# DLRM forward pass: embedding lookups, pairwise dot products, top MLP

A Trainium2 kernel in raw Bass, and a series of changes to it. Each change is traced through the code, then its result is given.

The kernel looks up 26 embedding tables for 512 samples, takes all pairwise dot products of the 27 feature vectors and runs a three-layer MLP. Fourteen small tables, taken in pairs and in passes of two or eight 128-row chunks, are looked up by matmuls: VectorE and ScalarE build one-hot matrices, ScalarE and VectorE split each table into a high and a low part, and TensorE sums both into PSUM. The other twelve tables are gathered by GpSimd DMAs into the ring `rows`, transposed by TensorE and copied into `cols`. The dot products and the MLP then run over four tiles of 128 samples, with PSUM emptied by ScalarE and VectorE. Engines are ordered only by hand-written semaphore counts, which for the passes come from prefix sums such as `CHUNKS_BEFORE`, `DVE_BEFORE` and `ACT_BEFORE`.

## The inputs

The reference program's inputs, by name, type and shape:

~~~text
r_dense_features: float32 [512, 128]
ids: int32 [512, 26]
tbl_0: float32 [125000, 128]
tbl_1: float32 [1250, 128]
tbl_2: float32 [1000, 128]
tbl_3: float32 [12500, 128]
tbl_4: float32 [1000, 128]
tbl_5: float32 [12500, 128]
tbl_6: float32 [1250, 128]
tbl_7: float32 [1000, 128]
tbl_8: float32 [1250, 128]
tbl_9: float32 [1000, 128]
tbl_10: float32 [1000, 128]
tbl_11: float32 [12500, 128]
tbl_12: float32 [1000, 128]
tbl_13: float32 [1000, 128]
tbl_14: float32 [12500, 128]
tbl_15: float32 [1000, 128]
tbl_16: float32 [1250, 128]
tbl_17: float32 [12500, 128]
tbl_18: float32 [1250, 128]
tbl_19: float32 [12500, 128]
tbl_20: float32 [1250, 128]
tbl_21: float32 [1000, 128]
tbl_22: float32 [1000, 128]
tbl_23: float32 [1000, 128]
tbl_24: float32 [1250, 128]
tbl_25: float32 [1000, 128]
W_top1: float32 [607, 512]
b_top1: float32 [512]
W_top2: float32 [512, 256]
b_top2: float32 [256]
W_top3: float32 [256, 1]
~~~

## The kernel

This version passes the check below.

~~~python
from contextlib import ExitStack
import concourse.bass as bass
import numpy as np
from concourse import mybir
F32 = mybir.dt.float32
F32R = mybir.dt.float32r
I32 = mybir.dt.int32
U32 = mybir.dt.uint32
ALU = mybir.AluOpType
ACT = mybir.ActivationFunctionType
P = 128
BATCH = 512
TILES = BATCH // P
DIM = 128
NUM_TABLES = 26
NODES = NUM_TABLES + 1
SLOTS = 32
QUAD = 32
TABLE_ROWS = [125000, 1250, 1000, 12500, 1000, 12500, 1250, 1000, 1250, 1000, 1000, 12500, 1000,
              1000, 12500, 1000, 1250, 12500, 1250, 12500, 1250, 1000, 1000, 1000, 1250, 1000]
FULL_CHUNKS = 8
ACT_CHUNK = FULL_CHUNKS - 1
LONG_CHUNKS = 2
NUM_PICKED = 14
PAIRS = NUM_PICKED // 2
SHORT_ROWS = P * FULL_CHUNKS
BY_ROWS = sorted((f for f, rows in enumerate(TABLE_ROWS) if rows <= P * (FULL_CHUNKS + LONG_CHUNKS)),
                 key=lambda f: TABLE_ROWS[f])[:NUM_PICKED]
LONG = [f for f in BY_ROWS if TABLE_ROWS[f] > SHORT_ROWS]
PICKED = LONG + [f for f in BY_ROWS if f not in LONG]
PASSES = []
for pair in range(PAIRS):
    if 2 * pair < len(LONG):
        PASSES.append((pair, SHORT_ROWS, LONG_CHUNKS, True, False))
        PASSES.append((pair, 0, FULL_CHUNKS, False, True))
    else:
        PASSES.append((pair, 0, FULL_CHUNKS, True, True))
NP = len(PASSES)
CHUNKS_OF = [n for _, _, n, _, _ in PASSES]
DVE_CHUNKS = [min(n, ACT_CHUNK) for n in CHUNKS_OF]
ACT_CHUNKS = [n - d for n, d in zip(CHUNKS_OF, DVE_CHUNKS)]
CHUNKS_BEFORE = [sum(CHUNKS_OF[:p]) for p in range(NP + 1)]
DVE_BEFORE = [sum(DVE_CHUNKS[:p]) for p in range(NP + 1)]
ACT_BEFORE = [sum(ACT_CHUNKS[:p]) for p in range(NP + 1)]
LAST_PASS = [max(p for p in range(NP) if PASSES[p][0] == pair) for pair in range(PAIRS)]
FIRST_PASS = [min(p for p in range(NP) if PASSES[p][0] == pair) for pair in range(PAIRS)]
GATHERED = [f for f in range(NUM_TABLES) if f not in PICKED]
NODE_AT = [0] + [1 + f for f in PICKED + GATHERED]
FIRST_GATHERED = 1 + NUM_PICKED
IDS_RING = 2
PASS_RING = 3
TABLE_RING = 2 * PASS_RING
GROUPS = [range(s, min(s + 4, len(GATHERED))) for s in range(0, len(GATHERED), 4)]
NG = len(GROUPS)
GATHER_RING = 3
PICK_TURNS = {NP - 3: [(0, 0)], NP - 2: [(0, 1)], NP - 1: [(0, 2), (1, 0)]}
DENSE_PASS = 2
PAUSES = {(3, 1): 1, (3, 2): 2}
LANDED = {0: [(2, 2), (3, 0)], 2: [(3, 1)]}
LO_AFTER = [[0], [1, 2]] + [[p + 1] for p in range(2, NP - 1)] + [[]]
def raw_slot(p):
    return 2 * ((p - NP) % PASS_RING)
def last_use(p, c):
    for q in range(p - 1, -1, -1):
        if c < CHUNKS_OF[q]:
            return CHUNKS_BEFORE[q] + c + 1
    return None
IN_COLUMNS = np.arange(P).reshape(2, 2, QUAD).transpose(0, 2, 1).reshape(P)
REPEATS = [0, 1, 9]
SLOT_NODE = list(range(NODES)) + REPEATS
LAYERS = [[(30, 23), (30, 19), (30, 5), (28, 1)],
          [(8, 2), (10, 7), (15, 11), (19, 15)]]
CHUNKS = 4
BIAS_QUAD, BIAS_ROW = 3, P - 1
H1, H2 = 512, 256
K1, K2 = H1 // P, H2 // P
H1_ACT = 3
PARTS = [(0, QUAD // 2), (QUAD // 2, QUAD)]
def pair_rows():
    held = {}
    for quads in LAYERS:
        for q, (rows, c0) in enumerate(quads):
            for k in range(CHUNKS):
                for r in range(rows):
                    held[QUAD * q + r, k] = (SLOT_NODE[r], c0 + k)
    at = {}
    for place, (i, c) in held.items():
        if i != c:
            at[min(i, c), max(i, c)] = place
    assert len(at) == NODES * (NODES - 1) // 2
    out = []
    for (i, c), (part, chunk) in at.items():
        a, b = sorted((NODE_AT[i], NODE_AT[c]))
        out.append((part, chunk, DIM + a * NODES - a * (a + 1) // 2 + (b - a - 1)))
    return out
def mover(t, g):
    return ["scalar", "scalar", "vector"][g] if t == 0 else ["scalar", "vector"][g % 2]
def moved_count(engine, tile, group):
    return sum(mover(t, g) == engine for t in range(tile + 1) for g in range(NG)
               if (t, g) <= (tile, group))
def pieces_of(t):
    return PARTS if t == 0 else [(0, QUAD)]
def pieces_before(t):
    return sum(len(pieces_of(u)) for u in range(t))
def build(nc, dense, ids, ids_picked, picked_tables, tables, w1, w2, last_weights, out):
    with ExitStack() as ctx:
        def sb(name, shape, dt=F32):
            return ctx.enter_context(nc.sbuf_tensor(name, shape, dt))
        def psum(name, shape):
            return ctx.enter_context(nc.psum_tensor(name, shape, F32))
        def sem(name):
            return ctx.enter_context(nc.semaphore(name))
        ids_sb = sb("ids_sb", [P, TILES, NUM_TABLES], I32)
        ids_row = sb("ids_row", [P, IDS_RING, 2, BATCH], I32)
        dense_sb = sb("dense_sb", [P, TILES, DIM])
        w2_sb = sb("w2_sb", [P, K1, H2])
        last_sb = sb("last_sb", [P, 2, K2])
        w3_sb, b2_sb = last_sb[:, 0], last_sb[:, 1]
        identity = sb("identity", [P, P])
        row_number = {0: sb("row_number", [P, FULL_CHUNKS]), SHORT_ROWS: sb("row_number_long", [P, LONG_CHUNKS])}
        minus_row = sb("minus_row", [P, FULL_CHUNKS])
        distance = sb("distance", [P, 2, BATCH])
        table_raw = sb("table_raw", [P, TABLE_RING, FULL_CHUNKS, DIM])
        table_hi = sb("table_hi", [P, 2, 2, FULL_CHUNKS, DIM], F32R)
        table_lo = sb("table_lo", [P, 2, 2, FULL_CHUNKS, DIM], F32R)
        onehot = sb("onehot", [P, FULL_CHUNKS, 2, BATCH], F32R)
        w1_slots = table_raw[:, 0:3].rearrange("p s c d -> p (s c d)")
        w1_sb = w1_slots.rearrange("p (c o) -> p c o", o=H1)
        rows = sb("rows", [P, GATHER_RING, len(GATHERED), DIM])
        dense_t = sb("dense_t", [DIM, BATCH])
        cols = sb("cols", [DIM, BATCH, SLOTS])
        z = sb("z", [P, 2, CHUNKS, P])
        h1 = sb("h1", [P, 2, K1, P])
        h2 = sb("h2", [P, 2, K2, P])
        y_sb = sb("y_sb", [1, BATCH])
        dots_ps = psum("dots_ps", [P, QUAD, 2, SLOTS])
        acc_ps = [psum("acc_ps0", [P, 512]), psum("acc_ps1", [P, 512])]
        turn_ps = [psum("turn_ps0", [P, 4, P]), psum("turn_ps1", [P, 4, P])]
        spare = [dots_ps[:, 8 * i:8 * (i + 1)].rearrange("p b e c -> p (b e c)") for i in range(2)]
        def picked_ps(pair):
            return [acc_ps[0][:], acc_ps[1][:]] if (PAIRS - 1 - pair) % 2 == 0 else spare
        def h1_ps(o):
            return acc_ps[0][:, o * P:(o + 1) * P] if o < H1_ACT else acc_ps[1][:, 0:P]
        def h2_ps(t, o):
            if t >= TILES - 2:
                return turn_ps[o][:, 0, :]
            return acc_ps[0][:, 3 * P:4 * P] if o == 0 else acc_ps[1][:, P:2 * P]
        def y_ps(t):
            return turn_ps[1][0:1, 1, :] if t >= TILES - 2 else acc_ps[1][0:1, 2 * P:3 * P]
        ids_in = sem("ids_in")
        ids_row_in = [sem(f"ids_row_in{i}") for i in range(IDS_RING)]
        dense_in = sem("dense_in")
        w1_in = sem("w1_in")
        w2_in = sem("w2_in")
        small_in = sem("small_in")
        table_in = [sem(f"table_in{i}") for i in range(TABLE_RING)]
        rows_in = [[sem(f"rows_in{t}_{g}") for g in range(NG)] for t in range(TILES)]
        ones_ready = sem("ones_ready")
        identity_ready = sem("identity_ready")
        numbers_ready = sem("numbers_ready")
        cleared = sem("cleared")
        hi_ready = sem("hi_ready")
        lo_ready = sem("lo_ready")
        onehot_ready = {"scalar": sem("onehot_ready_act"), "vector": sem("onehot_ready_dve")}
        distance_ready = sem("distance_ready")
        hi_used = sem("hi_used")
        chunk_done = sem("chunk_done")
        last_done = sem("last_done")
        picked_moved = sem("picked_moved")
        first_moved = sem("first_moved")
        rest_moved = sem("rest_moved")
        dense_turned = sem("dense_turned")
        dense_moved = sem("dense_moved")
        turned = sem("turned")
        turned_moved = {"scalar": sem("turned_moved_act"), "vector": sem("turned_moved_dve")}
        dots_done = sem("dots_done")
        under_moved = {"scalar": sem("under_moved_act"), "vector": sem("under_moved_dve")}
        z_ready = {"scalar": sem("z_ready_act"), "vector": sem("z_ready_dve")}
        w1_folded = sem("w1_folded")
        layer1_done = sem("layer1_done")
        h1_ready = {"scalar": sem("h1_ready_act"), "vector": sem("h1_ready_dve")}
        layer2_done = sem("layer2_done")
        h2_ready = {"scalar": sem("h2_ready_act"), "vector": sem("h2_ready_dve")}
        layer3_done = sem("layer3_done")
        y_moved = sem("y_moved")
        out_done = sem("out_done")
        block = ctx.enter_context(nc.Block())
        @block.sync
        def _(sp):
            def load_ids_row(pair):
                src = ids_picked[pair:pair + 1].to_broadcast([P, 2, BATCH])
                sp.dma_start(ids_row[:, pair % IDS_RING], src).then_inc(ids_row_in[pair % IDS_RING], 16)
            def load_tables(p):
                n = CHUNKS_OF[p]
                for i in range(2):
                    slot = raw_slot(p) + i
                    r0 = 2 * P * CHUNKS_BEFORE[p] + i * P * n
                    src = picked_tables[r0:r0 + P * n].rearrange("(p c) d -> p c d", c=n)
                    sp.dma_start(table_raw[:, slot, 0:n], src).then_inc(table_in[slot], 16)
            load_ids_row(0)
            load_tables(0)
            load_tables(1)
            load_ids_row(1)
            load_tables(2)
            sp.dma_start(dense_sb[:], dense).then_inc(dense_in, 16)
            sp.dma_start(w2_sb[:], w2).then_inc(w2_in, 16)
            sp.dma_start(last_sb[:], last_weights).then_inc(small_in, 16)
            for pair in range(IDS_RING, PAIRS):
                p = FIRST_PASS[pair]
                if p >= PASS_RING:
                    sp.wait_ge(lo_ready, p - PASS_RING + 1)
                    load_tables(p)
                last = LAST_PASS[pair - IDS_RING]
                sp.wait_ge(onehot_ready["vector"], DVE_BEFORE[last + 1])
                sp.wait_ge(onehot_ready["scalar"], ACT_BEFORE[last + 1])
                load_ids_row(pair)
            sp.wait_ge(lo_ready, NP - 1)
            sp.dma_start(w1_sb, w1).then_inc(w1_in, 16)
            sp.wait_ge(y_moved, TILES)
            sp.dma_start(out.rearrange("(o b) c -> o (b c)", o=1), y_sb[:]).then_inc(out_done, 16)
            sp.wait_ge(out_done, 16)
        @block.gpsimd
        def _(pool):
            nc.gpsimd.iota(row_number[0][:], pattern=[[1, FULL_CHUNKS]], base=0, channel_multiplier=FULL_CHUNKS,
                           allow_small_or_imprecise_dtypes=True).then_inc(numbers_ready, 1)
            nc.gpsimd.iota(row_number[SHORT_ROWS][:], pattern=[[1, LONG_CHUNKS]], base=SHORT_ROWS,
                           channel_multiplier=LONG_CHUNKS,
                           allow_small_or_imprecise_dtypes=True).then_inc(numbers_ready, 1)
            nc.gpsimd.iota(minus_row[:], pattern=[[-1, FULL_CHUNKS]], base=0, channel_multiplier=-FULL_CHUNKS,
                           allow_small_or_imprecise_dtypes=True).then_inc(numbers_ready, 1)
            nc.gpsimd.memset(identity[:], 1.0).then_inc(ones_ready, 1)
            pool.wait_ge(ones_ready, 1)
            nc.gpsimd.affine_select(out=identity[:], in_=identity[:], compare_op=ALU.is_equal, fill=0.0,
                                    base=0, pattern=[[-1, P]],
                                    channel_multiplier=1).then_inc(identity_ready, 1)
            pool.wait_ge(ids_in, 16)
            for t in range(TILES):
                for g, group in enumerate(GROUPS):
                    if t >= GATHER_RING:
                        pool.wait_ge(turned, (t - GATHER_RING) * NG + g + 1)
                    if (t, g) in PAUSES:
                        pool.wait_ge(dots_done, 2 * (PAUSES[t, g] + 1))
                    for n in group:
                        f = GATHERED[n]
                        index = bass.IndirectOffsetOnAxis(ap=ids_sb[:, t, f:f + 1].bitcast(U32), axis=0)
                        nc.gpsimd.indirect_dma_start(rows[:, t % GATHER_RING, n, :], None, tables[f][:, :],
                                                     index).then_inc(rows_in[t][g], 16)
        def move_turned(engine, wait_ge, copy, t, g):
            if t >= TILES or mover(t, g) != engine:
                return
            wait_ge(turned, t * NG + g + 1)
            n0, n1 = FIRST_GATHERED + GROUPS[g][0], FIRST_GATHERED + GROUPS[g][-1] + 1
            bank = turn_ps[(1 + t * NG + g) % 2]
            copy(cols[:, t * P:(t + 1) * P, n0:n1].rearrange("d b n -> d n b"),
                 bank[:, 0:n1 - n0, :]).then_inc(turned_moved[engine], 1)
        def move_columns(copy, t, s, samples, layer):
            b0, b1 = samples
            for q, (rows_of, c0) in enumerate(LAYERS[layer]):
                src = dots_ps[QUAD * s:QUAD * s + rows_of, b0:b1, s % 2, c0 - 1:c0 - 1 + CHUNKS]
                last = copy(z[QUAD * q:QUAD * q + rows_of, t % 2, :, QUAD * s + b0:QUAD * s + b1],
                            src.rearrange("i b c -> i c b"))
            return last
        def move_under(engine, wait_ge, copy, t, i, s):
            wait_ge(dots_done, 2 * t + (i + 1 if len(pieces_of(t)) == 2 else 2))
            if t >= 2:
                wait_ge(layer1_done, 2 * (t - 1))
            if t == 0:
                wait_ge(cleared, 2)
            move_columns(copy, t, s, pieces_of(t)[i], 0).then_inc(under_moved[engine], 1)
        def move_over(engine, wait_ge, copy, t, i, s):
            wait_ge(under_moved[engine], 2 * (pieces_before(t) + i) + s // 2 + 1)
            move_columns(copy, t, s, pieces_of(t)[i], 1).then_inc(z_ready[engine], 1)
        @block.scalar
        def _(act):
            act.dma_start(ids_sb[:], ids).then_inc(ids_in, 16)
            def copy(dst, src):
                return nc.scalar.activation(dst, src, ACT.Copy)
            def split_hi(p):
                n = CHUNKS_OF[p]
                if p >= 2:
                    act.wait_ge(hi_used, p - 1)
                    act.wait_ge(lo_ready, p - 1)
                for i in range(2):
                    slot = raw_slot(p) + i
                    act.wait_ge(table_in[slot], 16 * (p // PASS_RING + 1))
                    copy(table_hi[:, p % 2, i, 0:n], table_raw[:, slot, 0:n]).then_inc(hi_ready, 1)
            def measure(p):
                pair = PASSES[p][0]
                act.wait_ge(ids_row_in[pair % IDS_RING], 16 * (pair // IDS_RING + 1))
                if ACT_BEFORE[p] == 0:
                    act.wait_ge(numbers_ready, 3)
                else:
                    act.wait_ge(onehot_ready["scalar"], ACT_BEFORE[p])
                nc.scalar.activation(distance[:], ids_row[:, pair % IDS_RING], ACT.Abs,
                                     bias=minus_row[:, ACT_CHUNK:ACT_CHUNK + 1]).then_inc(distance_ready, 1)
            def finish_onehot(p):
                used = last_use(p, ACT_CHUNK)
                if used:
                    act.wait_ge(chunk_done, used)
                act.wait_ge(distance_ready, ACT_BEFORE[p + 1])
                nc.scalar.activation(onehot[:, ACT_CHUNK], distance[:], ACT.Relu, bias=1.0,
                                     scale=-1.0).then_inc(onehot_ready["scalar"], 1)
            def move_picked(pair):
                act.wait_ge(chunk_done, CHUNKS_BEFORE[LAST_PASS[pair] + 1])
                for i in range(2):
                    place = 1 + 2 * pair + i
                    src = picked_ps(pair)[i]
                    if place in REPEATS:
                        copy(cols[:, :, NODES + REPEATS.index(place)], src)
                    copy(cols[:, :, place], src).then_inc(picked_moved, 1)
            def move_group(t, g):
                move_turned("scalar", act.wait_ge, copy, t, g)
            def move_dense(part):
                turned_ps = turn_ps[0][:].rearrange("d t b -> d (t b)")
                if part == 0:
                    act.wait_ge(dense_turned, 1)
                    copy(dense_t[:].rearrange("d (h e j) -> d h e j", e=2, j=QUAD),
                         turned_ps.rearrange("d (h j e) -> d h e j", e=2, j=QUAD)).then_inc(dense_moved, 1)
                else:
                    slot = 0 if part == 1 else NODES + REPEATS.index(0)
                    copy(cols[:, :, slot], turned_ps).then_inc(dense_moved, 1)
            split_hi(0)
            measure(1)
            finish_onehot(1)
            split_hi(1)
            for p in range(1, NP):
                if p >= 2:
                    measure(p)
                if p + 1 < NP:
                    split_hi(p + 1)
                if p >= 2:
                    finish_onehot(p)
                for t, g in PICK_TURNS.get(p - 1, ()):
                    move_group(t, g)
                if PASSES[p - 1][4]:
                    move_picked(PASSES[p - 1][0])
                if p - DENSE_PASS in (1, 2, 3):
                    move_dense(p - DENSE_PASS - 1)
            for t, g in PICK_TURNS.get(NP - 1, ()):
                move_group(t, g)
            act.wait_ge(last_done, 1)
            copy(cols[:, 0:P, NUM_PICKED - 1], picked_ps(PAIRS - 1)[0][:, 0:P]).then_inc(first_moved, 1)
            copy(cols[:, P:BATCH, NUM_PICKED - 1], picked_ps(PAIRS - 1)[0][:, P:BATCH]).then_inc(rest_moved, 1)
            for g in range(NG):
                if (1, g) not in PICK_TURNS[NP - 1]:
                    move_group(1, g)
            act.wait_ge(small_in, 16)
            def evacuate(t, i, s):
                move_under("scalar", act.wait_ge, copy, t, i, s)
                move_over("scalar", act.wait_ge, copy, t, i, s)
            def activate1(t):
                act.wait_ge(layer1_done, 2 * t + 1)
                if t >= 2:
                    act.wait_ge(layer2_done, 2 * (t - 1))
                nc.scalar.activation(h1[:, t % 2, 0:H1_ACT, :].rearrange("p k b -> p (k b)"),
                                     acc_ps[0][:, 0:H1_ACT * P], ACT.Relu).then_inc(h1_ready["scalar"], 1)
            def activate2(t):
                act.wait_ge(layer2_done, 2 * t + 1)
                if t >= 2:
                    act.wait_ge(layer3_done, t - 1)
                nc.scalar.activation(h2[:, t % 2, 0, :], h2_ps(t, 0), ACT.Relu,
                                     bias=b2_sb[:, 0:1]).then_inc(h2_ready["scalar"], 1)
            for i in range(2):
                evacuate(0, i, 0)
                evacuate(0, i, 2)
            for t in range(TILES):
                move_group(t + 2, 0)
                if t + 1 < TILES:
                    evacuate(t + 1, 0, 0)
                activate1(t)
                if t == 0:
                    for g in range(2, NG):
                        move_group(t + 2, g)
                if t + 1 < TILES:
                    evacuate(t + 1, 0, 2)
                activate2(t)
                if t >= 1:
                    for g in range(2, NG):
                        move_group(t + 2, g)
        @block.vector
        def _(dve):
            copy = nc.vector.tensor_copy
            nc.vector.memset(z[0:QUAD * BIAS_QUAD], 0.0)
            nc.vector.memset(z[QUAD * BIAS_QUAD:P], 1.0).then_inc(cleared, 1)
            nc.vector.memset(cols[:, :, len(SLOT_NODE):SLOTS], 0.0).then_inc(cleared, 1)
            def make_onehot(p):
                pair, first_row = PASSES[p][0:2]
                dve.wait_ge(ids_row_in[pair % IDS_RING], 16 * (pair // IDS_RING + 1))
                for c in range(DVE_CHUNKS[p]):
                    used = last_use(p, c)
                    if used:
                        dve.wait_ge(chunk_done, used)
                    nc.vector.tensor_scalar(onehot[:, c], ids_row[:, pair % IDS_RING],
                                            row_number[first_row][:, c:c + 1], None,
                                            ALU.is_equal).then_inc(onehot_ready["vector"], 1)
            def split_lo(p):
                n = CHUNKS_OF[p]
                slot = raw_slot(p)
                dve.wait_ge(hi_ready, 2 * p + 2)
                if p >= 2:
                    dve.wait_ge(chunk_done, CHUNKS_BEFORE[p - 1])
                nc.vector.tensor_tensor(table_lo[:, p % 2, :, 0:n], table_raw[:, slot:slot + 2, 0:n],
                                        table_hi[:, p % 2, :, 0:n], ALU.subtract).then_inc(lo_ready, 1)
            def move_group(t, g):
                move_turned("vector", dve.wait_ge, copy, t, g)
            dve.wait_ge(numbers_ready, 3)
            for p in range(NP):
                make_onehot(p)
                for q in LO_AFTER[p]:
                    split_lo(q)
                for t, g in PICK_TURNS.get(p, ()):
                    move_group(t, g)
            dve.wait_ge(w1_in, 16)
            nc.vector.tensor_tensor(w1_sb[:, CHUNKS], w1_sb[:, CHUNKS], w1_sb[:, CHUNKS + 1],
                                    ALU.add).then_inc(w1_folded, 1)
            dve.wait_ge(last_done, 2)
            copy(cols[:, 0:P, NUM_PICKED], picked_ps(PAIRS - 1)[1][:, 0:P]).then_inc(first_moved, 1)
            for g in range(NG):
                if (1, g) not in PICK_TURNS[NP - 1]:
                    move_group(1, g)
            copy(cols[:, P:BATCH, NUM_PICKED], picked_ps(PAIRS - 1)[1][:, P:BATCH]).then_inc(rest_moved, 1)
            dve.wait_ge(small_in, 16)
            def under(t, i, s):
                move_under("vector", dve.wait_ge, copy, t, i, s)
            def over(t, i, s):
                move_over("vector", dve.wait_ge, copy, t, i, s)
            def activate1(t):
                dve.wait_ge(layer1_done, 2 * t + 2)
                if t >= 2:
                    dve.wait_ge(layer2_done, 2 * (t - 1))
                nc.vector.tensor_scalar(h1[:, t % 2, H1_ACT, :], h1_ps(H1_ACT), 0.0, None,
                                        ALU.max).then_inc(h1_ready["vector"], 1)
            def activate2(t):
                dve.wait_ge(layer2_done, 2 * t + 2)
                if t >= 2:
                    dve.wait_ge(layer3_done, t - 1)
                nc.vector.tensor_scalar(h2[:, t % 2, 1, :], h2_ps(t, 1), b2_sb[:, 1:2], 0.0,
                                        ALU.add, ALU.max).then_inc(h2_ready["vector"], 1)
            def move_y(t):
                dve.wait_ge(layer3_done, t + 1)
                copy(y_sb[:, t * P:(t + 1) * P], y_ps(t)).then_inc(y_moved, 1)
            for i in range(2):
                for s in (1, 3):
                    under(0, i, s)
                    over(0, i, s)
            for t in range(TILES):
                if t >= 1:
                    move_y(t - 1)
                move_group(t + 2, 1)
                if t + 1 < TILES:
                    under(t + 1, 0, 1)
                    over(t + 1, 0, 1)
                if t + 1 < TILES:
                    under(t + 1, 0, 3)
                activate1(t)
                if t + 1 < TILES:
                    over(t + 1, 0, 3)
                activate2(t)
            move_y(TILES - 1)
        @block.tensor
        def _(pe):
            def pick(p):
                pair, _, n, first, last_one = PASSES[p]
                sums = picked_ps(pair)
                pe.wait_ge(hi_ready, 2 * p + 2)
                if first and pair >= 2:
                    pe.wait_ge(picked_moved, 2 * (pair - 1))
                for c in range(n):
                    if c == ACT_CHUNK:
                        pe.wait_ge(onehot_ready["scalar"], ACT_BEFORE[p + 1])
                    else:
                        pe.wait_ge(onehot_ready["vector"], DVE_BEFORE[p] + c + 1)
                    for i in range(2):
                        last = nc.tensor.matmul(sums[i], table_hi[:, p % 2, i, c, :], onehot[:, c, i, :],
                                                start=first and c == 0, stop=False)
                last.then_inc(hi_used, 1)
                if p == DENSE_PASS:
                    turn_dense()
                for t, g in PICK_TURNS.get(p, ()):
                    turn(t, g)
                pe.wait_ge(lo_ready, p + 1)
                def low(i, c):
                    return nc.tensor.matmul(sums[i], table_lo[:, p % 2, i, c, :],
                                            onehot[:, c, i, :], start=False, stop=last_one and c == n - 1)
                if p < NP - 1:
                    for c in range(n):
                        low(0, c)
                        low(1, c).then_inc(chunk_done, 1)
                else:
                    for i in range(2):
                        for c in range(n):
                            last = low(i, c)
                        last.then_inc(last_done, 1)
            def turn_dense():
                pe.wait_ge(dense_in, 16)
                for t in range(TILES):
                    last = nc.tensor.transpose(turn_ps[0][:, t, :], dense_sb[:, t, :], identity[:])
                last.then_inc(dense_turned, 1)
            def turn(t, g):
                if t >= TILES:
                    return
                m = t * NG + g
                pe.wait_ge(rows_in[t][g], 16 * len(GROUPS[g]))
                if m == 1:
                    pe.wait_ge(dense_moved, 3)
                if m >= 2:
                    before = ((m - 2) // NG, (m - 2) % NG)
                    engine = mover(*before)
                    pe.wait_ge(turned_moved[engine], moved_count(engine, *before))
                for i, n in enumerate(GROUPS[g]):
                    last = nc.tensor.transpose(turn_ps[(1 + m) % 2][:, i, :], rows[:, t % GATHER_RING, n, :],
                                               identity[:])
                last.then_inc(turned, 1)
            def dots(t, between=None):
                if t == 0:
                    pe.wait_ge(dense_moved, 3)
                    pe.wait_ge(picked_moved, NUM_PICKED - 2)
                    pe.wait_ge(first_moved, 2)
                    pe.wait_ge(cleared, 2)
                for u, g in LANDED.get(t, ()):
                    pe.wait_ge(rows_in[u][g], 16 * len(GROUPS[g]))
                if t == 1:
                    pe.wait_ge(rest_moved, 2)
                for engine in ("scalar", "vector"):
                    pe.wait_ge(turned_moved[engine], moved_count(engine, t, NG - 1))
                for i, (b0, b1) in enumerate(PARTS):
                    for engine in ("scalar", "vector"):
                        if t == 1:
                            pe.wait_ge(z_ready[engine], 2 * (i + 1))
                        if t >= 2:
                            pe.wait_ge(z_ready[engine], 2 * pieces_before(t))
                    for b in range(b0, b1):
                        for g in range(2):
                            first = t * P + 2 * QUAD * g + 2 * b
                            two = cols[:, first:first + 2, :]
                            last = nc.tensor.matmul(dots_ps[2 * QUAD * g:2 * QUAD * (g + 1), b, :, 0:NODES - 1],
                                                    two.rearrange("d b n -> d (b n)"), two[:, :, 1:NODES],
                                                    start=True, stop=True)
                    last.then_inc(dots_done, 1)
                    if i == 0 and between:
                        between()
            def layer1_dense(t):
                if t == 0:
                    pe.wait_ge(w1_folded, 1)
                    pe.wait_ge(rest_moved, 2)
                for o in range(K1):
                    if t >= 1 and o == 0:
                        pe.wait_ge(h1_ready["scalar"], t)
                        pe.wait_ge(h2_ready["scalar"], min(t, TILES - 2))
                    if t >= 1 and o == H1_ACT:
                        pe.wait_ge(h1_ready["vector"], t)
                        pe.wait_ge(y_moved, min(t, TILES - 2))
                    nc.tensor.matmul(h1_ps(o), w1_sb[:, CHUNKS, o * P:(o + 1) * P],
                                     dense_t[:, t * P:(t + 1) * P], start=o in (0, H1_ACT), stop=False,
                                     skip_group_check=True)
            def layer1(t, blocks):
                pe.wait_ge(z_ready["scalar"], 2 * pieces_before(t + 1))
                pe.wait_ge(z_ready["vector"], 2 * pieces_before(t + 1))
                for o in blocks:
                    for c in range(CHUNKS):
                        last = nc.tensor.matmul(h1_ps(o), w1_sb[:, c, o * P:(o + 1) * P], z[:, t % 2, c, :],
                                                start=False, stop=(c == CHUNKS - 1), skip_group_check=True)
                last.then_inc(layer1_done, 1)
            def layer2(t):
                if t == 0:
                    pe.wait_ge(w2_in, 16)
                if t >= 1:
                    pe.wait_ge(y_moved, t)
                pe.wait_ge(h1_ready["scalar"], t + 1)
                for o in range(K2):
                    for k in range(K1):
                        if o == 0 and k == H1_ACT:
                            pe.wait_ge(h1_ready["vector"], t + 1)
                        last = nc.tensor.matmul(h2_ps(t, o), w2_sb[:, k, o * P:(o + 1) * P],
                                                h1[:, t % 2, k, :], start=(k == 0), stop=(k == K1 - 1))
                    last.then_inc(layer2_done, 1)
            def layer3(t):
                if t == 0:
                    pe.wait_ge(small_in, 16)
                pe.wait_ge(h2_ready["scalar"], t + 1)
                pe.wait_ge(h2_ready["vector"], t + 1)
                for k in range(K2):
                    last = nc.tensor.matmul(y_ps(t), w3_sb[:, k:k + 1], h2[:, t % 2, k, :],
                                            start=(k == 0), stop=(k == K2 - 1))
                last.then_inc(layer3_done, 1)
            pe.wait_ge(identity_ready, 1)
            for p in range(NP):
                pick(p)
            for g in range(NG):
                if (1, g) not in PICK_TURNS[NP - 1]:
                    turn(1, g)
            dots(0)
            layer1_dense(0)
            dots(1)
            turn(2, 0)
            turn(2, 1)
            layer1(0, range(H1_ACT))
            for g in range(2, NG):
                turn(2, g)
            layer1(0, (H1_ACT,))
            layer2(0)
            for t in range(1, TILES):
                if t + 1 < TILES:
                    dots(t + 1, between=lambda: layer3(t - 1))
                    turn(t + 2, 0)
                    turn(t + 2, 1)
                layer1_dense(t)
                if t + 1 == TILES:
                    layer3(t - 1)
                layer1(t, range(H1_ACT))
                layer1(t, (H1_ACT,))
                layer2(t)
                for g in range(2, NG):
                    turn(t + 2, g)
            layer3(TILES - 1)
def kernel(**inputs):
    import concourse.bacc as bacc
    from concourse.bass_utils import run_bass_kernel_spmd
    nc = bacc.Bacc("TRN2", target_bir_lowering=False, num_devices=1)
    arrays = {}
    def declare(name, a):
        a = np.ascontiguousarray(a)
        arrays[name] = a
        return nc.dram_tensor(name, a.shape, mybir.dt.from_np(a.dtype), kind="ExternalInput").ap()
    w = np.asarray(inputs["W_top1"])
    w1 = np.zeros((P, CHUNKS + 2, H1), w.dtype)
    part, chunk, row = np.array(pair_rows()).T
    w1[part, chunk] = w[row]
    w1[BIAS_ROW, 0] = inputs["b_top1"]
    w1[:, CHUNKS] = w[:DIM]
    w1[:, CHUNKS + 1] = w[-DIM:]
    order = (np.arange(TILES)[:, None] * P + IN_COLUMNS).reshape(BATCH)
    ids = np.asarray(inputs["ids"])[order]
    padded = np.zeros((2 * P * CHUNKS_BEFORE[NP], DIM), w.dtype)
    for p, (pair, first_row, n, _, _) in enumerate(PASSES):
        for i in range(2):
            part = np.asarray(inputs[f"tbl_{PICKED[2 * pair + i]}"])[first_row:first_row + P * n]
            r0 = 2 * P * CHUNKS_BEFORE[p] + i * P * n
            padded[r0:r0 + len(part)] = part
    out = nc.dram_tensor("out_y", (BATCH, 1), F32, kind="ExternalOutput").ap()
    build(nc,
          declare("dense", np.asarray(inputs["r_dense_features"])[order].reshape(TILES, P, DIM).transpose(1, 0, 2)),
          declare("ids", ids.reshape(TILES, P, NUM_TABLES).transpose(1, 0, 2)),
          declare("ids_picked", ids[:, PICKED].T.reshape(PAIRS, 2, BATCH)),
          declare("picked_tables", padded),
          {f: declare(f"tbl_{f}", inputs[f"tbl_{f}"]) for f in GATHERED},
          declare("w1", w1),
          declare("w2", np.asarray(inputs["W_top2"]).reshape(K1, P, H2).transpose(1, 0, 2)),
          declare("last_weights", np.stack([np.asarray(inputs["W_top3"]).reshape(K2, P).T,
                                            np.asarray(inputs["b_top2"]).reshape(K2, P).T], axis=1)),
          out)
    result = run_bass_kernel_spmd(nc, [arrays], core_ids=[0])
    return result.results[0]["out_y"]
~~~

## The check

Each version is built for the chip and then run in the instruction-level simulator with its race detector on. The run must end, and the outputs must be finite and agree with the reference within bounds. A version can fail by a data race (a PSUM bank conflict among them), a semaphore race, a deadlock, NaN or inf, wrong values, a read of memory that it has not written, or a refusal by the build. The simulator fills memory that was never written with NaN and refuses most reads of bytes that still belong to an earlier tile.

## Change 1, to the kernel above

~~~diff
--- before.py
+++ after.py
@@ -44,6 +44,7 @@
 ACT_BEFORE = [sum(ACT_CHUNKS[:p]) for p in range(NP + 1)]
 LAST_PASS = [max(p for p in range(NP) if PASSES[p][0] == pair) for pair in range(PAIRS)]
 FIRST_PASS = [min(p for p in range(NP) if PASSES[p][0] == pair) for pair in range(PAIRS)]
+LO_PIECE = 4
 GATHERED = [f for f in range(NUM_TABLES) if f not in PICKED]
 NODE_AT = [0] + [1 + f for f in PICKED + GATHERED]
 FIRST_GATHERED = 1 + NUM_PICKED
@@ -399,8 +400,12 @@
                 dve.wait_ge(hi_ready, 2 * p + 2)
                 if p >= 2:
                     dve.wait_ge(chunk_done, CHUNKS_BEFORE[p - 1])
-                nc.vector.tensor_tensor(table_lo[:, p % 2, :, 0:n], table_raw[:, slot:slot + 2, 0:n],
-                                        table_hi[:, p % 2, :, 0:n], ALU.subtract).then_inc(lo_ready, 1)
+                for i in range(2):
+                    for c0 in range(0, n, LO_PIECE):
+                        part = slice(c0, min(c0 + LO_PIECE, n))
+                        last = nc.vector.tensor_tensor(table_lo[:, p % 2, i, part], table_raw[:, slot + i, part],
+                                                       table_hi[:, p % 2, i, part], ALU.subtract)
+                last.then_inc(lo_ready, 1)
             def move_group(t, g):
                 move_turned("vector", dve.wait_ge, copy, t, g)
             dve.wait_ge(numbers_ready, 3)
~~~

The change splits the single subtraction in `split_lo` into one per table and per `LO_PIECE` chunks, with `lo_ready` incremented by the last piece alone. Two things are to be checked: whether `lo_ready` reaching `p + 1` implies that every piece of `table_lo` is written and `table_raw` fully read, and whether the slices cover exactly chunks `0:n` of both tables in short and full passes.

`dve.wait_ge(hi_ready, 2 * p + 2)` and, from pass 2 on, `dve.wait_ge(chunk_done, CHUNKS_BEFORE[p - 1])` stand in front of the first piece, so they cover all of them. A full pass has four subtractions and a short pass two; `last.then_inc(lo_ready, 1)` still adds one per pass. The Trainium skill's page "VectorE: DVE Perf Modes" says that a DRAIN follows every op, but that it is no fence: an op that follows with no wait can find about the last 32 columns of the write in front of it stale. No piece reads what another piece wrote, and the kernel above already puts one increment on the last of four VectorE copies, in `move_columns`. The last piece also stands behind the others on VectorE's queue, which is strict FIFO. When it completes, all pieces are written and `table_raw` is read, so `lo_ready` at `p + 1` covers the pass.

The slices start at `range(0, n, LO_PIECE)`. For n = 8 they are 0:4 and 4:8. For n = 2 the only start is 0, and `min(c0 + LO_PIECE, n)` ends the slice at 2. With `i` at 0 and 1, `slot + i` names the two slots that `slot:slot + 2` named. Each element of chunks `0:n` of both tables is written exactly once, and nothing outside them is touched.

Verdict: it passes the check.

Result: the version passed the check.

## Change 2, to the kernel above

~~~diff
--- before.py
+++ after.py
@@ -52,11 +52,11 @@
 TABLE_RING = 2 * PASS_RING
 GROUPS = [range(s, min(s + 4, len(GATHERED))) for s in range(0, len(GATHERED), 4)]
 NG = len(GROUPS)
-GATHER_RING = 3
+GATHER_RING = 4
 PICK_TURNS = {NP - 3: [(0, 0)], NP - 2: [(0, 1)], NP - 1: [(0, 2), (1, 0)]}
 DENSE_PASS = 2
-PAUSES = {(3, 1): 1, (3, 2): 2}
-LANDED = {0: [(2, 2), (3, 0)], 2: [(3, 1)]}
+PAUSES = {}
+LANDED = {}
 LO_AFTER = [[0], [1, 2]] + [[p + 1] for p in range(2, NP - 1)] + [[]]
 def raw_slot(p):
     return 2 * ((p - NP) % PASS_RING)
@@ -205,15 +205,15 @@
             sp.dma_start(dense_sb[:], dense).then_inc(dense_in, 16)
             sp.dma_start(w2_sb[:], w2).then_inc(w2_in, 16)
             sp.dma_start(last_sb[:], last_weights).then_inc(small_in, 16)
-            for pair in range(IDS_RING, PAIRS):
-                p = FIRST_PASS[pair]
-                if p >= PASS_RING:
-                    sp.wait_ge(lo_ready, p - PASS_RING + 1)
-                    load_tables(p)
-                last = LAST_PASS[pair - IDS_RING]
-                sp.wait_ge(onehot_ready["vector"], DVE_BEFORE[last + 1])
-                sp.wait_ge(onehot_ready["scalar"], ACT_BEFORE[last + 1])
-                load_ids_row(pair)
+            for p in range(PASS_RING, NP):
+                sp.wait_ge(lo_ready, p - PASS_RING + 1)
+                load_tables(p)
+                pair = PASSES[p][0]
+                if PASSES[p][3] and pair >= IDS_RING:
+                    last = LAST_PASS[pair - IDS_RING]
+                    sp.wait_ge(onehot_ready["vector"], DVE_BEFORE[last + 1])
+                    sp.wait_ge(onehot_ready["scalar"], ACT_BEFORE[last + 1])
+                    load_ids_row(pair)
             sp.wait_ge(lo_ready, NP - 1)
             sp.dma_start(w1_sb, w1).then_inc(w1_in, 16)
             sp.wait_ge(y_moved, TILES)
@@ -324,11 +324,11 @@
             finish_onehot(1)
             split_hi(1)
             for p in range(1, NP):
-                if p >= 2:
+                if p >= 2 and ACT_CHUNKS[p]:
                     measure(p)
                 if p + 1 < NP:
                     split_hi(p + 1)
-                if p >= 2:
+                if p >= 2 and ACT_CHUNKS[p]:
                     finish_onehot(p)
                 for t, g in PICK_TURNS.get(p - 1, ()):
                     move_group(t, g)
~~~

The change deepens `GATHER_RING` to 4, empties `PAUSES` and `LANDED`, makes the table-load loop run over passes, and guards `measure` and `finish_onehot` with `ACT_CHUNKS[p]`. Two things are to be checked: whether the larger `rows` fits in SBUF beside the other buffers, and whether the rewritten loop loads every pass and every `ids_row` pair only after its slot is free.

`NUM_PICKED = 14` leaves twelve gathered tables, so `rows` takes 4 x 12 x 128 x 4 = 24,576 bytes per partition. Beside it stand `cols` with 65,536, `onehot` 32,768, `table_raw` 24,576, `table_hi` and `table_lo` 16,384 each and `ids_row` 8,192. Then come four buffers of 4,096 (`w2_sb`, `distance`, `z`, `h1`), three of 2,048 (`dense_sb`, `dense_t`, `h2`) and 1,016 bytes of small ones. The sum is 211,960.

The Trainium skill's page "SBUF — State Buffer" leaves about 208 KiB of a partition usable, once the DMA-descriptor scratch is taken off. That leaves about 900 bytes before any padding. `y_sb`, the last SBUF buffer declared, needs 512 x 4 = 2,048 bytes and does not fit.

The rewritten loop runs over passes 3 to 7. Each of them is the first pass of pair `p - 1`, so tables and `ids_row` are loaded behind the same waits as in the kernel above. The build stops while the buffers are declared, in front of every engine's block, and refuses the kernel at `y_sb`.

Verdict: the build refuses it.

Result: the version was refused by the build.

~~~text
AssertionError: ran out of SBUF while allocating tensor y_sb (dt.float32[1, 512]); need 2048B, have 832B (base=228512, top=229344)
  line 641, in kernel: build(nc,
  line 135, in build: y_sb = sb("y_sb", [1, BATCH])
  line 108, in sb: return ctx.enter_context(nc.sbuf_tensor(name, shape, dt))
~~~

## Change 3, to the kernel above

~~~diff
--- before.py
+++ after.py
@@ -21,7 +21,7 @@
 FULL_CHUNKS = 8
 ACT_CHUNK = FULL_CHUNKS - 1
 LONG_CHUNKS = 2
-NUM_PICKED = 14
+NUM_PICKED = 16
 PAIRS = NUM_PICKED // 2
 SHORT_ROWS = P * FULL_CHUNKS
 BY_ROWS = sorted((f for f, rows in enumerate(TABLE_ROWS) if rows <= P * (FULL_CHUNKS + LONG_CHUNKS)),
@@ -205,15 +205,15 @@
             sp.dma_start(dense_sb[:], dense).then_inc(dense_in, 16)
             sp.dma_start(w2_sb[:], w2).then_inc(w2_in, 16)
             sp.dma_start(last_sb[:], last_weights).then_inc(small_in, 16)
-            for pair in range(IDS_RING, PAIRS):
-                p = FIRST_PASS[pair]
-                if p >= PASS_RING:
-                    sp.wait_ge(lo_ready, p - PASS_RING + 1)
-                    load_tables(p)
-                last = LAST_PASS[pair - IDS_RING]
-                sp.wait_ge(onehot_ready["vector"], DVE_BEFORE[last + 1])
-                sp.wait_ge(onehot_ready["scalar"], ACT_BEFORE[last + 1])
-                load_ids_row(pair)
+            for p in range(PASS_RING, NP):
+                sp.wait_ge(lo_ready, p - PASS_RING + 1)
+                load_tables(p)
+                pair = PASSES[p][0]
+                if PASSES[p][3] and pair >= IDS_RING:
+                    last = LAST_PASS[pair - IDS_RING]
+                    sp.wait_ge(onehot_ready["vector"], DVE_BEFORE[last + 1])
+                    sp.wait_ge(onehot_ready["scalar"], ACT_BEFORE[last + 1])
+                    load_ids_row(pair)
             sp.wait_ge(lo_ready, NP - 1)
             sp.dma_start(w1_sb, w1).then_inc(w1_in, 16)
             sp.wait_ge(y_moved, TILES)
@@ -324,11 +324,11 @@
             finish_onehot(1)
             split_hi(1)
             for p in range(1, NP):
-                if p >= 2:
+                if p >= 2 and ACT_CHUNKS[p]:
                     measure(p)
                 if p + 1 < NP:
                     split_hi(p + 1)
-                if p >= 2:
+                if p >= 2 and ACT_CHUNKS[p]:
                     finish_onehot(p)
                 for t, g in PICK_TURNS.get(p - 1, ()):
                     move_group(t, g)
~~~

The change raises `NUM_PICKED` to 16, loads tables by pass rather than by pair, and skips `measure` and `finish_onehot` where `ACT_CHUNKS[p]` is zero. Two things are to be checked: whether the waits on `onehot_ready` and `distance_ready` match the increments when a later pair also has a short pass, and whether `load_tables` and `load_ids_row` refill each ring slot only after its last reader.

Sixteen picked tables include four long ones, so passes 0 and 2 have two chunks and the other eight have eight. `ACT_CHUNKS` begins 0, 1, 0, 1 and `ACT_BEFORE` begins 0, 0, 1, 1, 2. ScalarE runs `measure` and `finish_onehot` for passes 1 and 3 to 9, one increment each. `measure(3)` waits for `ACT_BEFORE[3]` = 1, given by `finish_onehot(1)`, and raises `distance_ready` to 2. `finish_onehot(3)` waits for exactly that, `ACT_BEFORE[4]`, and makes the scalar count the 2 that `pick(3)` awaits at chunk 7. Pass 2 has no chunk 7.

The loop loads passes 3 to 9 behind the three loaded first. Pass `p` waits for `lo_ready` at `p - 2`, which ends `split_lo(p - 3)`, the last reader of its raw slot. `ids_row` is reloaded at passes 4 to 9 for pairs 2 to 7; pass 3 is not a first pass. Pair 2 waits for 9 vector and 1 scalar one-hots, the end of pass 1. Pair 3 waits for 18 and 2, the end of pass 3, which is pair 1's last. Later pairs follow the same sums.

Verdict: it passes the check.

Result: the version passed the check.

## Change 4, on top of change 3

~~~diff
--- before.py
+++ after.py
@@ -328,7 +328,7 @@
                     measure(p)
                 if p + 1 < NP:
                     split_hi(p + 1)
-                if p >= 2 and ACT_CHUNKS[p]:
+                if p >= 2:
                     finish_onehot(p)
                 for t, g in PICK_TURNS.get(p - 1, ()):
                     move_group(t, g)
~~~

The change removes the `ACT_CHUNKS[p]` guard from `finish_onehot`, so it runs in every pass from 2 on, while `measure` keeps its guard. Two things are to be checked: whether `onehot_ready["scalar"]` reaches `ACT_BEFORE[p + 1]` only once pass `p`'s own `onehot[:, ACT_CHUNK]` is written, and whether each `finish_onehot` reads a `distance` measured for its pass.

With 16 tables picked, `ACT_CHUNKS` begins 0, 1, 0, 1 and `ACT_BEFORE` begins 0, 0, 1, 1, 2. In pass 2, `finish_onehot(2)` now waits for `distance_ready` at `ACT_BEFORE[3]` = 1, which `measure(1)` gave. It writes `onehot[:, ACT_CHUNK]` and raises `onehot_ready["scalar"]` to 2. That is the count `pick(3)` takes as `ACT_BEFORE[4]`, and it is reached before pass 3's own one-hot is written.

`measure` skips pass 2, so `finish_onehot(2)` reads the `distance` of pass 1. The next write of `distance` is in `measure(3)`, which waits for `onehot_ready["scalar"]` at `ACT_BEFORE[3]` = 1. `finish_onehot(1)` already met that count. The read in `finish_onehot(2)` is covered by count 2, which `measure(3)` does not await, and count 1 does not cover it, so the write races with that read.

The early count is a second fault: it lets `pick(3)` use pair 0's one-hot for pair 1. The write it collides with, in `finish_onehot(3)`, stands behind `measure(3)` on ScalarE's queue, so the race on `distance` is met first.

Verdict: it fails with a data race.

Result: the version failed with a data race.

~~~text
RaceCondition: Single-core race (core 0)
WRITE(distance) without proper synchronization with prior op READ(distance) which is Activation instruction #12, but this WRITE is only synchronized with Activation instructions through #7.
Prior Instruction I-271 : ACT Activation wait:S[distance_ready]>=1 out=[dt.float32r@onehot_set+7168:[[8192, 128], [1, 1024]]] in=[dt.float32@distance_set:[[1024, 128], [1, 1024]], 1, -1, 0] func=ActivationFunctionType.Relu  update:S[onehot_ready_act]++1
Current Instruction I-278 : ACT Activation wait:S[onehot_ready_act]>=1 out=[dt.float32@distance_set:[[1024, 128], [1, 1024]]] in=[dt.int32@ids_row_set+1024:[[2048, 128], [1, 1024]], dt.float32@minus_row_set+7:[[8, 128], [1, 1]], 1, 0] func=ActivationFunctionType.Abs  update:S[distance_ready]++1
Prior Instruction Traceback:
  File
~~~

## Change 5, on top of change 3

~~~diff
--- before.py
+++ after.py
@@ -52,11 +52,11 @@
 TABLE_RING = 2 * PASS_RING
 GROUPS = [range(s, min(s + 4, len(GATHERED))) for s in range(0, len(GATHERED), 4)]
 NG = len(GROUPS)
-GATHER_RING = 3
+GATHER_RING = 4
 PICK_TURNS = {NP - 3: [(0, 0)], NP - 2: [(0, 1)], NP - 1: [(0, 2), (1, 0)]}
 DENSE_PASS = 2
-PAUSES = {(3, 1): 1, (3, 2): 2}
-LANDED = {0: [(2, 2), (3, 0)], 2: [(3, 1)]}
+PAUSES = {}
+LANDED = {}
 LO_AFTER = [[0], [1, 2]] + [[p + 1] for p in range(2, NP - 1)] + [[]]
 def raw_slot(p):
     return 2 * ((p - NP) % PASS_RING)
~~~

The change deepens `GATHER_RING` from 3 to 4 and empties `PAUSES` and `LANDED`, with 16 tables picked. Two things are to be checked: whether `rows`, with four slots of `len(GATHERED)` entries, fits in SBUF beside the other buffers, and whether the gathers and transposes stay correctly ordered by `rows_in` when neither `turned` nor `dots_done` holds the gathers back.

`rows` takes 4 x 10 x 128 x 4 = 20,480 bytes of each partition, because 16 picked tables leave ten gathered ones. All other buffers together take 189,432 bytes: `cols` 65,536, `onehot` 32,768, `table_raw`, `table_hi` and `table_lo` together 57,344, and 33,784 in the rest. The sum is 209,912. About 208 KiB of a partition is usable, so some 3,000 bytes are left for padding and every buffer fits.

`t >= GATHER_RING` is false for tiles 0 to 3 and `PAUSES` is empty, so Pool waits for nothing inside the gather loop; the wait for `ids_in` stands in front of it. Four tiles now have four slots, and each `rows[:, t % GATHER_RING, n, :]` is written once in the whole kernel; no earlier contents need protecting. The only reader is `turn(t, g)`, which waits for `rows_in[t][g]` at `16 * len(GROUPS[g])`, that is 64, 64 or 32. Each of these semaphores serves one tile and group, and each gather adds 16 in all, so the full count means that every gather of the group has landed. `dots` reads `cols`, which `turned_moved` orders, and so needs nothing from `LANDED`.

Verdict: it passes the check.

Result: the version passed the check.

## Change 6, on top of change 5

~~~diff
--- before.py
+++ after.py
@@ -328,7 +328,7 @@
                     measure(p)
                 if p + 1 < NP:
                     split_hi(p + 1)
-                if p >= 2 and ACT_CHUNKS[p]:
+                if p >= 2:
                     finish_onehot(p)
                 for t, g in PICK_TURNS.get(p - 1, ()):
                     move_group(t, g)
~~~

The change calls `finish_onehot` in every pass from 2 on, leaving `measure` under the `ACT_CHUNKS[p]` guard. Two things are to be checked: whether every `finish_onehot` has a `distance` from a `measure` of the same pass, and whether the count of `onehot_ready["scalar"]` stays equal to `ACT_BEFORE` at the waits in `pick`, `measure` and the `ids_row` reload.

`distance` is written only by `measure` and read only by `finish_onehot`. With 16 tables picked, passes 0 and 2 have two chunks, so `measure` runs for passes 1, 3, 4 and on, while `finish_onehot` now runs for 1, 2, 3 and on. `finish_onehot(2)` waits for `distance_ready` at `ACT_BEFORE[3]` = 1, met since `measure(1)`, and reads the distances of pass 1.

The increments of `onehot_ready["scalar"]` give 1, 2 and 3 after passes 1, 2 and 3, but `ACT_BEFORE[2]` to `ACT_BEFORE[4]` are 1, 1 and 2. `measure(3)` waits for `ACT_BEFORE[3]` = 1, which `finish_onehot(1)` gave. It overwrites `distance` with no wait for the read in `finish_onehot(2)`, whose completion is count 2. This is a data race on `distance`.

`pick(3)` and the `ids_row` reload for pair 3 also wait one short, for 2. They come later: only the copies of `move_picked(0)` stand between `finish_onehot(2)` and `measure(3)`, while those two first need the vector one-hots of pass 3.

Verdict: it fails with a data race.

Result: the version failed with a data race.

~~~text
RaceCondition: Single-core race (core 0)
WRITE(distance) without proper synchronization with prior op READ(distance) which is Activation instruction #12, but this WRITE is only synchronized with Activation instructions through #7.
Prior Instruction I-266 : ACT Activation wait:S[distance_ready]>=1 out=[dt.float32r@onehot_set+7168:[[8192, 128], [1, 1024]]] in=[dt.float32@distance_set:[[1024, 128], [1, 1024]], 1, -1, 0] func=ActivationFunctionType.Relu  update:S[onehot_ready_act]++1
Current Instruction I-273 : ACT Activation wait:S[onehot_ready_act]>=1 out=[dt.float32@distance_set:[[1024, 128], [1, 1024]]] in=[dt.int32@ids_row_set+1024:[[2048, 128], [1, 1024]], dt.float32@minus_row_set+7:[[8, 128], [1, 1]], 1, 0] func=ActivationFunctionType.Abs  update:S[distance_ready]++1
Prior Instruction Traceback:
  File
~~~

## Change 7, on top of change 5

~~~diff
--- before.py
+++ after.py
@@ -324,7 +324,7 @@
             finish_onehot(1)
             split_hi(1)
             for p in range(1, NP):
-                if p >= 2 and ACT_CHUNKS[p]:
+                if p >= 2:
                     measure(p)
                 if p + 1 < NP:
                     split_hi(p + 1)
~~~

The change calls `measure` in every pass from 2 on, while `finish_onehot` stays under the `ACT_CHUNKS[p]` guard. Two things are to be checked: whether each write of `distance` is ordered after the preceding accesses of that buffer, and whether `distance_ready` reaching `ACT_BEFORE[p + 1]` means that the `measure` of pass `p` itself has completed.

`ACT_CHUNKS[2]` is 0, yet ScalarE now runs `measure(2)`. It waits for `onehot_ready["scalar"]` at `ACT_BEFORE[2]` = 1, given by `finish_onehot(1)`, and writes `distance`. No `finish_onehot(2)` follows to read it and raise the count. The next writer is `measure(3)`, which waits for `ACT_BEFORE[3]`, again 1. That count stood before `measure(2)` began, so no semaphore orders the second write of `distance` behind the first, and the two race.

Both writes use pair 1's `ids_row` slot and the same column of `minus_row`, so they store equal values; this pair of writes by itself changes no value, but nothing orders it, and that is what the detector refuses.

`distance_ready` is already 2 after `measure(2)`, and `finish_onehot(3)` waits for `ACT_BEFORE[4]` = 2, so it does not wait for `measure(3)`. Every later `finish_onehot` is likewise one short: pass 4 waits for 3, which `measure(3)` gives. This second fault is met after the first, because `finish_onehot(3)` stands behind `measure(3)` on ScalarE's queue.

Verdict: it fails with a data race.

Result: the version failed with a data race.

~~~text
RaceCondition: Single-core race (core 0)
WRITE(distance) without proper synchronization with prior op WRITE(distance) which is Activation instruction #10, but this WRITE is only synchronized with Activation instructions through #7.
Prior Instruction I-260 : ACT Activation wait:S[onehot_ready_act]>=1 out=[dt.float32@distance_set:[[1024, 128], [1, 1024]]] in=[dt.int32@ids_row_set+1024:[[2048, 128], [1, 1024]], dt.float32@minus_row_set+7:[[8, 128], [1, 1]], 1, 0] func=ActivationFunctionType.Abs  update:S[distance_ready]++1
Current Instruction I-273 : ACT Activation wait:S[onehot_ready_act]>=1 out=[dt.float32@distance_set:[[1024, 128], [1, 1024]]] in=[dt.int32@ids_row_set+1024:[[2048, 128], [1, 1024]], dt.float32@minus_row_set+7:[[8, 128], [1, 1]], 1, 0] func=ActivationFunctionType.Abs  update:S[distance_ready]++1
~~~
